# A change to a kernel

A Trainium2 kernel in raw Bass. Each change is traced through the code before it is run; then its result is given, and at the end why.

## The inputs

From the reference program:

~~~python
kernel_name = 'mk_sandwich_d1_jaxref_r8_7c907a'
~~~

The reference program's inputs, by name, type and shape:

~~~text
L0_attn_x: float32 [16, 512, 128]
L0_attn_w_qkv: float32 [384, 128]
L0_attn_b_qkv: float32 [384]
L0_attn_w_lepe: float32 [128, 1, 3]
L0_attn_b_lepe: float32 [128]
L0_ffn_gate_w: float32 [8, 128]
L0_ffn_gate_b: float32 [8]
L0_ffn_w1: float32 [8, 256, 128]
L0_ffn_b1: float32 [8, 256]
L0_ffn_w3: float32 [8, 256, 128]
L0_ffn_b3: float32 [8, 256]
L0_ffn_w2: float32 [8, 128, 128]
L0_ffn_b2: float32 [8, 128]
L0_ffn_sw1: float32 [256, 128]
L0_ffn_sb1: float32 [256]
L0_ffn_sw3: float32 [256, 128]
L0_ffn_sb3: float32 [256]
L0_ffn_sw2: float32 [128, 128]
L0_ffn_sb2: float32 [128]
~~~

## The kernel

This version passes the check below. Parts that the changes do not touch are left out, as marked.

~~~python
import concourse.bass as bass
from concourse import mybir
from contextlib import ExitStack
F32 = mybir.dt.float32
F32R = mybir.dt.float32r
BF16 = mybir.dt.bfloat16
I32 = mybir.dt.int32
U32 = mybir.dt.uint32
ALU = mybir.AluOpType
ACT = mybir.ActivationFunctionType
AX = mybir.AxisListType
P = 128
B, N, C = 16, 512, 128
H, D = 16, 8
QC = N // P
NE, TOPK, F = 8, 2, 128
EXP_ALL = NE + 1
ALPHA, LIMIT, EPS = 1.702, 7.0, 1e-5
SCALE = 1.0 / (D ** 0.5)
PARTS = 3
ROWS_QK = PARTS * PARTS * D
ROWS_ALL = ROWS_QK + PARTS
QPARTS = 2 * PARTS - 1
HALF = H // 2
# ... lines 25 to 30 stand in the diff
        self.i, self.c = i, c
    def __add__(self, k):
        return Batch(self.i, self.c + k)
    def number(self):
        return self.c if isinstance(self.i, int) else self.i * 2 + self.c
    @property
    def par(self):
        return self.c % 2
    @property
    def live(self):
        return not isinstance(self.i, int) or 0 <= self.c < B
    def done(self, per, extra=0):
        if isinstance(self.i, int):
            return self.c * per + extra
        return self.i * (2 * per) + (self.c * per + extra)
    def done_par(self, per):
        return (self.i + (self.c // 2 + 1)) * per
def due(count):
    return not isinstance(count, int) or count > 0
def attention(nc, x_in, wqkvT, chan, bv, rope_cos, rope_sin, perm, ident, X, load_weights):
    nc.disable_value_cache = True
    es = ExitStack()
    with es:
        def sb(name, shape, dt):
            return es.enter_context(nc.sbuf_tensor(name, shape, dt))
        def sem(name):
            return es.enter_context(nc.semaphore(name))
        WQKV = sb("WQKV", [P, 3 * C], F32)
        PERM = sb("PERM", [P, P], F32)
        IDF = sb("IDF", [P, P], F32)
        IDB = sb("IDB", [P, P], BF16)
        CHAN = sb("CHAN", [P, 7], F32)
        BP1 = sb("BP1", [P, 2], F32)
        BV = sb("BV", [P, C], F32)
        COS = sb("COS", [P, N], F32)
        SIN = sb("SIN", [P, N], F32)
        NHALF = sb("NHALF", [P, QC], F32)
        ST0 = sb("ST0", [P, QC, 6], F32)
        MV0 = sb("MV0", [P, QC, 2], F32)
        VE0 = sb("VE0", [P, QC], F32)
        RS0 = sb("RS0", [P, QC], F32)
        XN = sb("XN", [P, QC, C], F32)
        ST1 = sb("ST1", [P, QC, 6], F32)
# ... lines 74 to 79 stand in the diff
        MX = sb("MX", [P, QC, H], F32)
        MP = sb("MP", [P, 2, QC, PARTS, HALF], BF16)
        MR = sb("MR", [P, 2, QC, HALF], F32)
        XT = sb("XT", [P, 2, N], F32)
        EXQ = sb("EXQ", [P, 2, N], F32)
        EL = sb("EL", [P, 2, N], F32)
        ROT = sb("ROT", [P, 2, N], F32)
# ... lines 87 to 92 stand in the diff
        KS = [sb(f"KS{i}", [P, H, N], BF16) for i in range(2)]
        V = [sb(f"V{i}", [P, QC, H, VW], F32) for i in range(2)]
# ... lines 95 to 102 stand in the diff
        consts = sem("consts_loaded")
        passed = sem("passed")
        zeros_set, ones_set, lead = sem("zeros_set"), sem("ones_set"), sem("constants_set")
        x_loaded = [sem(f"x_loaded{i}") for i in range(2)]
        stats0, aggr0, eps0, rstd0, xn_ready = (sem(s) for s in ("stats0", "aggr0", "eps0", "rstd0", "xn_ready"))
        xT_psum, xT_ready = sem("xT_psum"), sem("xT_ready")
        qk_psum = [sem(f"qk_psum{w}") for w in range(2)]
        qk_exp = [sem(f"qk_exp{w}") for w in range(2)]
        qk_min = [sem(f"qk_min{w}") for w in range(2)]
        qk_elu = [sem(f"qk_elu{w}") for w in range(2)]
        rot_psum = [sem(f"rot_psum{w}") for w in range(2)]
        rot_cos = [sem(f"rot_cos{w}") for w in range(2)]
        rot_sin = [sem(f"rot_sin{w}") for w in range(2)]
        rot_sum = [sem(f"rot_sum{w}") for w in range(2)]
        part1 = [sem(f"part1_{w}") for w in range(2)]
        resid = [sem(f"resid{w}") for w in range(2)]
        part2 = [sem(f"part2_{w}") for w in range(2)]
        part3 = [sem(f"part3_{w}") for w in range(2)]
        parts_stored = [sem(f"parts_stored{w}") for w in range(2)]
        stacked = [[sem(f"stacked{p}{h}") for h in range(2)] for p in range(2)]
        s_psum = sem("s_psum")
        s_max = sem("s_max")
        mx_step = [sem(f"max_split_step{h}") for h in range(2)]
        mT_psum = sem("mT_psum")
        mT_ready = sem("mT_ready")
        m_stored = sem("m_stored")
        m_stacked = [[sem(f"m_stacked{p}{h}") for h in range(2)] for p in range(2)]
        st_psum = sem("st_psum")
        st_exp = sem("st_exp")
        pv_done = sem("pv_done")
        ot_ready = sem("ot_ready")
        oT_psum = sem("oT_psum")
        recip = sem("recip")
# ... lines 136 to 145 stand in the diff
        def misc_bank(use):
            return psM[MISC.index(use) % 2]
        READER = {"xT": (2, xT_ready, 1, 1), "mT1": (0, mT_ready, 2, 2), "q": (2, qk_elu[0], 1, 1),
                  "O3": (-1, o_norm, 4, 4), "k": (2, qk_elu[1], 1, 1), "Rq": (2, rot_sin[0], 1, 1),
                  "Rk": (2, rot_sin[1], 1, 1), "O0": (0, o_norm, 4, 1), "lepeT": (-1, y_ready, 1, 1),
                  "mT0": (1, mT_ready, 2, 1), "O1": (0, o_norm, 4, 2), "V": (1, v_ready, 1, 1),
                  "vT": (1, vT_ready, 1, 1), "O2": (0, o_norm, 4, 3)}
        def misc_freed(pe, t, use):
            n = MISC.index(use)
            for back in range(2, 2 * len(MISC), 2):
                turn, m = divmod(n - back, len(MISC))
                of, reader, per, mine = READER[MISC[m]]
                b = t + turn + of
# ... lines 159 to 164 stand in the diff
                    emit(Batch(0, c))
                with eng.Fori(0, (B - 3 - FIRST) // 2) as i:
                    emit(Batch(i, FIRST))
                    emit(Batch(i, FIRST + 1))
                for c in range(B - 3, B + 1):
                    emit(Batch(0, c))
            return loop
        block = es.enter_context(nc.Block())
        @block.sync
        def _(sp):
            def load_x(b):
                if due(before := (b + (-2)).done_par(16)):
                    sp.wait_ge(x_loaded[b.par], before)
                sp.dma_start(X[:, bass.ds(b.number() * QC, QC), :],
                             x_in[bass.ds(b.number() * QC, QC)].rearrange("q p c -> p q c")).then_inc(x_loaded[b.par], 16)
            def iteration(t):
                if (t + 3).live:
# ... lines 182 to 199 left out
            def stack(t, b, hf):
# ... lines 201 to 205 left out
                for w, S in enumerate((QS, KS)):
                    for r in range(PARTS):
                        first = 0 if w else r
                        sp.dma_start(S[b.par][24 * r:24 * r + 24, HALF * hf:HALF * hf + HALF, :],
                                     SCR[w][b.par, HALF * hf:HALF * hf + HALF, first:first + PARTS].rearrange(
                                         "h a d n -> (a d) h n")).then_inc(stacked[b.par][hf], 16)
            def send_max(b, hf):
                sp.wait_ge(mT_ready, b.done(2, hf + 1))
                sp.dma_start(SCM[b.par, hf], MT[:, hf, :]).then_inc(m_stored, 16)
                sp.wait_ge(m_stored, b.done(32, 16 * (hf + 1)))
                sp.dma_start(QS[b.par][ROWS_QK:ROWS_ALL, HALF * hf:HALF * hf + HALF, :],
                             SCM[b.par, hf].rearrange("(a h) n -> a h n", a=PARTS)).then_inc(m_stacked[b.par][hf], 16)
            everywhere(iteration)(sp)
        @block.tensor
        def _(pe):
            pe.wait_ge(consts, 16 * NCONST)
            pe.wait_ge(lead, 3)
            def scores_t(t, h, kc, k):
                if kc == 0 and h % HALF == 0:
                    hf = h // HALF
                    pe.wait_ge(stacked[t.par][hf], t.done_par(LOADS))
                    pe.wait_ge(m_stacked[t.par][hf], t.done_par(16))
                if due(before := t.done(64, k - 1)):
                    pe.wait_ge(st_exp, before)
                nc.tensor.matmul(psST[k % 2][:], KS[t.par][0:ROWS_ALL, h, kc * P:(kc + 1) * P],
                                 QS[t.par][0:ROWS_ALL, h, :], start=True, stop=True).then_inc(st_psum, 1)
# ... lines 232 to 251 stand in the diff
                pe.wait_ge(ot_ready, b.done(4, g + 1))
                m = misc_bank(use)
                for qc in range(QC):
                    last = nc.tensor.transpose(m[:, qc * P:(qc + 1) * P], OT[:, g % 2, qc * P:(qc + 1) * P], IDF[:])
                last.then_inc(oT_psum, 1)
            def misc(t, s):
                nxt, prep, prev = t + 1, t + 2, t + (-1)
                if s == 0 and prep.live:
                    misc_freed(pe, t, "xT")
                    pe.wait_ge(xn_ready, prep.done(1, 1))
                    m = misc_bank("xT")
                    for qc in range(QC):
                        last = nc.tensor.transpose(m[:, qc * P:(qc + 1) * P], XN[:, qc, :], IDF[:])
                    last.then_inc(xT_psum, 1)
                if s == 1 and t.live:
                    misc_freed(pe, t, "mT1")
                    max_transposes(t, 1, "mT1")
                if s == 2 and prep.live:
                    misc_freed(pe, t, "q")
                    project(prep, 0, "q")
                if s == 3 and prep.live:
                    misc_freed(pe, t, "k")
                    project(prep, 1, "k")
                if s == 4 and prev.live:
                    misc_freed(pe, t, "O3")
                    out_transposes(prev, 3, "O3")
                if s in (5, 6) and prep.live:
                    w = s - 5
                    use = ("Rq", "Rk")[w]
                    misc_freed(pe, t, use)
                    pe.wait_ge(qk_elu[w], prep.done(1, 1))
                    nc.tensor.matmul(misc_bank(use)[:], PERM[:], EL[:, w, :], start=True, stop=True).then_inc(rot_psum[w], 1)
                if s == 7 and t.live:
                    misc_freed(pe, t, "O0")
# ... lines 286 to 292 stand in the diff
                    last.then_inc(lepeT_psum, 1)
                if s == 9 and nxt.live:
                    misc_freed(pe, t, "mT0")
                    max_transposes(nxt, 0, "mT0")
                if s == 10 and t.live:
                    misc_freed(pe, t, "O1")
                    out_transposes(t, 1, "O1")
                if s == 11 and nxt.live:
                    misc_freed(pe, t, "V")
                    pe.wait_ge(xT_ready, nxt.done(1, 1))
                    m = misc_bank("V")
                    for kc in range(QC):
                        last = nc.tensor.matmul(m[:, kc * P:(kc + 1) * P], XT[:, nxt.par, kc * P:(kc + 1) * P],
                                                WQKV[:, 2 * C:3 * C], start=True, stop=True)
                    last.then_inc(v_psum, 1)
                if s == 12 and nxt.live:
                    misc_freed(pe, t, "vT")
# ... lines 310 to 325 left out
            def iteration(t):
                nxt, prev = t + 1, t + (-1)
                for s in range(SLOTS):
                    g, kc = divmod(s, QC)
                    for j in range(HG):
                        if t.live:
                            scores_t(t, HG * g + j, kc, 4 * s + j)
                        if nxt.live:
                            scores(nxt, s, j, 4 * s + j)
                        if j == 1:
                            if s == 0 and prev.live:
                                values(prev, SLOTS - 1)
                            if s > 0 and t.live:
                                values(t, s - 1)
                    misc(t, s)
            everywhere(iteration)(pe)
        @block.scalar
        def _(act):
            for dst, src in ((IDF[:], ident), (WQKV[:], wqkvT), (CHAN[:], chan), (PERM[:], perm),
                             (COS[:], rope_cos), (SIN[:], rope_sin), (BV[:], bv.unsqueeze(0).to_broadcast([P, C]))):
                act.dma_start(dst, src).then_inc(consts, 16)
            load_weights(act)
            act.wait_ge(consts, 16 * NCONST)
# ... lines 349 to 361 stand in the diff
                        act.wait_ge(vT_psum, before)
                    nc.scalar.activation(XT[:, prep.par, :], misc_bank("xT")[:], ACT.Copy).then_inc(xT_ready, 1)
                if s == 2 and t.live:
                    copy_max(t, 1, "mT1")
                if s in (3, 4) and prep.live:
                    w = s - 3
                    act.wait_ge(qk_psum[w], prep.done(1, 1))
                    if due(before := prep.done(1, 0)):
                        act.wait_ge(qk_elu[w], before)
                    nc.scalar.activation(EXQ[:, w, :], misc_bank("qk"[w])[:], ACT.Exp,
                                         bias=CHAN[:, w:w + 1]).then_inc(qk_exp[w], 1)
                if s in (8, 9) and prep.live:
                    w = s - 8
                    act.wait_ge(rot_sum[w], prep.done(1, 1))
                    if due(before := prep.done(16 * (PARTS if w else QPARTS), 0)):
                        act.wait_ge(parts_stored[w], before)
                    nc.scalar.activation(PT[:, w, 0, :], ROT[:, w, :], ACT.Copy).then_inc(part1[w], 1)
                if s in (10, 11) and prep.live:
                    w = s - 10
                    act.wait_ge(resid[w], prep.done(1, 1))
                    nc.scalar.activation(PT[:, w, 1, :], RES[:, w, :], ACT.Copy).then_inc(part2[w], 1)
                if s == 10 and nxt.live:
# ... lines 384 to 391 stand in the diff
                    act.wait_ge(vT_ready, nxt.done(1, 1))
                    if due(before := (nxt + (-2)).done(1, 1)):
                        act.wait_ge(lepeT_psum, before)
                    nc.scalar.activation(LP[:, nxt.par, :], VT[:, 1:N + 1], ACT.Identity,
                                         bias=CHAN[:, 6:7], scale=CHAN[:, 4:5]).then_inc(lepe_mid, 1)
            def copy_max(b, hf, use):
                act.wait_ge(mT_psum, b.done(2, hf + 1))
                if due(before := b.done(32, 16 * (hf + 1) - 32)):
                    act.wait_ge(m_stored, before)
                nc.scalar.activation(MT[:, hf, :], misc_bank(use)[0:PARTS * HALF, 0:N // 2].bitcast(BF16),
                                     ACT.Copy).then_inc(mT_ready, 1)
            def iteration(t):
                for s in range(SLOTS):
                    for j in range(HG):
                        if t.live:
                            k = 4 * s + j
                            act.wait_ge(st_psum, t.done(64, k + 1))
# ... lines 409 to 416 left out
        def _(dve):
            nc.vector.memset(VT[:], 0.0)
            for p in range(2):
                last = nc.vector.memset(V[p][:], 0.0)
            last.then_inc(zeros_set, 1)
            dve.wait_ge(zeros_set, 1)
            for p in range(2):
                last = nc.vector.memset(V[p][:, :, :, D:D + 1], 1.0)
# ... lines 425 to 427 left out
            nc.vector.tensor_scalar(BP1[:], CHAN[:, 0:2], 1.0, None, ALU.add).then_inc(lead, 1)
            dve.wait_ge(lead, 3)
            def elu(b, w):
# ... lines 431 to 437 left out
                nc.vector.scalar_tensor_tensor(out=EL[:, w, :], in0=misc_bank("qk"[w])[:], scalar=BP1[:, w:w + 1],
                                               in1=EXQ[:, w, :], op0=ALU.add, op1=ALU.max).then_inc(qk_elu[w], 1)
            def normalise(b, g, use):
                m = misc_bank(use)[:].rearrange("p (q j v) -> p q j v", q=QC, j=HG)
# ... lines 442 to 446 left out
                if g == 0:
                    if due(before := b.done(1, -1)):
                        dve.wait_ge(z_ready, before)
                y = Y[:, b.par, :, g * HG * D:(g + 1) * HG * D].rearrange("p q (j d) -> p q j d", j=HG)
                nc.vector.tensor_tensor(y, m[:, :, :, 0:D], REC[:].unsqueeze(3).to_broadcast([P, QC, HG, D]),
                                        ALU.mult).then_inc(o_norm, 1)
            def extra(t, s, j):
                nxt, prep, prev, far = t + 1, t + 2, t + (-1), t + 3
# ... lines 455 to 458 left out
                if s in (6, 7) and j == 1 and prep.live:
# ... lines 460 to 463 left out
                    nc.vector.tensor_tensor(RES[:, w, :], misc_bank(("Rq", "Rk")[w])[:], SIN[:],
                                            ALU.mult).then_inc(rot_sin[w], 1)
                if s == 8 and j == 1 and t.live:
                    normalise(t, 0, "O0")
                if s == 9 and j == 1 and prev.live:
                    dve.wait_ge(lepeT_psum, prev.done(1, 1))
                    dve.wait_ge(o_norm, prev.done(4, 4))
                    nc.vector.tensor_tensor(Y[:, prev.par], misc_bank("lepeT")[:].rearrange("p (q c) -> p q c", q=QC),
                                            Y[:, prev.par],
                                            ALU.add).then_inc(y_ready, 1)
                if s == 11 and j == 1 and t.live:
                    normalise(t, 1, "O1")
                if s == 12 and j == 3 and nxt.live:
                    dve.wait_ge(v_psum, nxt.done(1, 1))
                    if due(before := (nxt + (-1)).done(16, 0)):
                        dve.wait_ge(pv_done, before)
                    nc.vector.tensor_tensor(
                        V[nxt.par][:, :, :, 0:D],
# ... lines 482 to 528 stand in the diff
                    for qc in range(QC):
                        last = nc.vector.tensor_scalar(XN[:, qc, :], X[:, far.number() * QC + qc, :], MV0[:, qc, 0:1],
                                                       RS0[:, qc:qc + 1], ALU.subtract, ALU.mult)
                    last.then_inc(xn_ready, 1)
            def iteration(t):
                nxt = t + 1
                for s in range(SLOTS):
                    for j in range(HG):
                        if nxt.live:
                            k = 4 * s + j
                            dve.wait_ge(s_psum, nxt.done(64, k + 1))
# ... lines 540 to 546 stand in the diff
        @block.gpsimd
        def _(pool):
            for p in range(2):
                nc.gpsimd.memset(KS[p][64:96, :, :], 1.0).then_inc(ones_set, 1)
                pool.wait_ge(ones_set, p + 1)
            nc.gpsimd.memset(NHALF[:], -0.5).then_inc(lead, 1)
            pool.wait_ge(consts, 16 * NCONST)
            pool.wait_ge(lead, 3)
            def split_max(b, hf):
                m = MX[:, :, HALF * hf:HALF * hf + HALF]
                n = [MP[:, hf, :, a, :] for a in range(PARTS)]
                r = MR[:, hf]
                pool.wait_ge(s_max, b.done(64, 32 * (hf + 1)))
                if due(before := b.done(2, hf - 1)):
                    pool.wait_ge(mT_psum, before)
                pool.sem_inc(passed, 1)
                step = mx_step[hf]
                nc.gpsimd.tensor_scalar(n[0], m, -1.0, 0.0, ALU.mult, ALU.add).then_inc(step, 1)
                pool.wait_ge(step, b.done(5, 1))
                nc.gpsimd.tensor_tensor(r, m, n[0], ALU.add).then_inc(step, 1)
                pool.wait_ge(step, b.done(5, 2))
                pool.sem_inc(passed, 1)
                nc.gpsimd.tensor_scalar(n[1], r, -1.0, 0.0, ALU.mult, ALU.add).then_inc(step, 1)
                pool.wait_ge(step, b.done(5, 3))
                nc.gpsimd.tensor_tensor(r, r, n[1], ALU.add).then_inc(step, 1)
                pool.wait_ge(step, b.done(5, 4))
                pool.sem_inc(passed, 1)
                nc.gpsimd.tensor_scalar(n[2], r, -1.0, 0.0, ALU.mult, ALU.add).then_inc(step, 1)
            def rsqrt(b, MV, VE, RS, aggr, eps, rstd, free):
                pool.wait_ge(aggr, b.done(1, 1))
                pool.sem_inc(passed, 1)
                nc.gpsimd.tensor_scalar(VE[:], MV[:, :, 1], 1.0, EPS, ALU.mult, ALU.add).then_inc(eps, 1)
                pool.wait_ge(eps, b.done(1, 1))
# ... lines 580 to 589 stand in the diff
                        if due(before := prep.done(1, 0)):
                            pool.wait_ge(resid[w], before)
                        nc.gpsimd.tensor_tensor(ROT[:, w, :], EL[:, w, :], COS[:], ALU.mult).then_inc(rot_cos[w], 1)
                    for w in range(2):
                        pool.wait_ge(rot_cos[w], prep.done(1, 1))
                        pool.wait_ge(rot_sin[w], prep.done(1, 1))
                        nc.gpsimd.tensor_tensor(ROT[:, w, :], ROT[:, w, :], RES[:, w, :], ALU.add).then_inc(rot_sum[w], 1)
                if nxt.live:
                    split_max(nxt, 0)
                for w in range(2):
# ... lines 600 to 617 stand in the diff
    with es:
        def sb(name, shape, dt):
            return es.enter_context(nc.sbuf_tensor(name, shape, dt))
        def sem(name):
            return es.enter_context(nc.semaphore(name))
        LAG = 3
        HA_BUFS = 3
        WH = [sb(f"WH{m}", [P, EXP_ALL, 2, F], F32R) for m in range(2)]
        WL = [sb(f"WL{m}", [P, EXP_ALL, 2, F], F32R) for m in range(2)]
        GH = sb("GH", [P, NE], F32R)
        GL = sb("GL", [P, NE], F32R)
        GW = sb("GW", [P, NE], F32)
        GB = sb("GB", [P, NE], F32)
        IDF = sb("IDFB", [P, P], F32)
        IOTA = sb("IOTA", [P, NE], F32)
        BIAS = sb("BIAS", [P, 2, 2, EXP_ALL], F32)
        BD = sb("BD", [EXP_ALL, C], F32)
        NHALF = sb("NHALFB", [P, QC], F32)
# ... lines 636 to 666 left out
        Z = sb("ZB", [P, QC, C], F32)
        OUT = sb("OUT", [P, 2, QC, C], F32)
        RING = 6
        psH = [es.enter_context(nc.psum_tensor(f"psH{i}", [P, N], F32)) for i in range(RING)]
        psY = es.enter_context(nc.psum_tensor("psY", [P, N], F32))
        psX = es.enter_context(nc.psum_tensor("psX", [P, N], F32))
        consts, ready = sem("constsB_loaded"), sem("gate_split")
        split = sem("weights_split")
        passed = sem("passedB")
        iota_done, wh_ready = sem("iota_done"), sem("weights_high")
        stats2, aggr2, eps2, rstd2, xn_ready = (sem(s) for s in ("stats2", "aggr2", "eps2", "rstd2", "xn2_ready"))
        stats3, aggr3, eps3, rstd3, z_ready = (sem(s) for s in ("stats3", "aggr3", "eps3", "rstd3", "z3_ready"))
# ... lines 679 to 706 left out
        block = es.enter_context(nc.Block())
# ... lines 708 to 722 left out
        def _(pe):
# ... lines 724 to 754 left out
            def prepare(b, s):
                if s == 2:
                    pe.wait_ge(xn_ready, b.done(1, 1))
# ... lines 758 to 762 left out
                if s == 4:
                    pe.wait_ge(xh_ready, b.done(1, 1))
                    pe.wait_ge(xl_ready, b.done(1, 1))
                    for qc in range(QC):
                        o = psX[:, qc * NE:(qc + 1) * NE]
                        for n, (xx, ww) in enumerate(((XH, GH), (XL, GH), (XH, GL))):
# ... lines 769 to 793 left out
        def _(act):
            act.wait_ge(consts, 16 * NCONST)
            act.wait_ge(weights, 16 * 3)
            nc.scalar.activation(GH[:], GW[:], ACT.Copy).then_inc(wh_ready, 1)
            def prepare(b, s):
                if s == 2:
# ... lines 800 to 802 left out
                    nc.scalar.activation(XH[:, b.par, :], psX[:], ACT.Copy).then_inc(xh_ready, 1)
# ... lines 804 to 806 left out
                if s == EXP_ALL:
# ... lines 808 to 810 left out
                    nc.scalar.activation(CWT[:, b.par, :], psX[0:EXP_ALL, :], ACT.Copy).then_inc(cwT_ready, 1)
# ... lines 812 to 829 left out
            def weigh(b, e):
                act.wait_ge(y_psum, b.done(EXP_ALL, e + 1))
                if e == 0:
                    act.wait_ge(gate_step, b.done(GATE_STEPS, GATE_STEPS))
                    if due(before := b.done(1, -1)):
                        act.wait_ge(z_ready, before)
# ... lines 836 to 838 left out
                for qc in range(QC):
                    to = ACC[:, b.par, qc, :] if e == 0 else YW[:, e % 2, qc, :]
                    last = nc.scalar.activation(to, psY[:, qc * C:(qc + 1) * C], ACT.Copy, scale=CW[:, b.par, qc, e:e + 1])
                last.then_inc(y_read, 1)
            def iteration(t):
                nxt, prev = t + 1, t + (-1)
                for e in range(EXP_ALL):
                    if not t.live and nxt.live:
                        for m, W in enumerate((W1, W3)):
                            last = nc.scalar.activation(WH[m][:, e], W[:, e].rearrange("p (f g) -> p g f", g=2), ACT.Copy)
# ... lines 849 to 870 left out
        def _(dve):
# ... lines 872 to 877 left out
            nc.vector.tensor_tensor(GL[:], GW[:], GH[:].bitcast(F32), ALU.subtract).then_inc(ready, 1)
            def split_weights(e):
                dve.wait_ge(wh_ready, 2 + e)
                for m, W in enumerate((W1, W3)):
                    nc.vector.tensor_tensor(WL[m][:, e], W[:, e].rearrange("p (f g) -> p g f", g=2),
                                            WH[m][:, e].bitcast(F32), ALU.subtract)
                nc.vector.tensor_scalar(W2[:, e], W2[:, e], 0.5, None, ALU.mult).then_inc(split, 1)
            def prepare(b, s):
                def step(n):
                    dve.wait_ge(gate_step, b.done(GATE_STEPS, n))
                if s == (0, 0):
                    for qc in range(QC):
                        last = nc.vector.bn_stats(ST2[:, qc, :], X[:, b.number() * QC + qc, :])
                    last.then_inc(stats2, 1)
                if s == (0, 2):
                    dve.wait_ge(stats2, b.done(1, 1))
                    dve.sem_inc(passed, 1)
# ... lines 895 to 897 left out
                if s == (1, 4):
                    dve.wait_ge(rstd2, b.done(1, 1))
                    for qc in range(QC):
                        last = nc.vector.tensor_scalar(XN[:, qc, :], X[:, b.number() * QC + qc, :], MV2[:, qc, 0:1],
                                                       RS2[:, qc:qc + 1], ALU.subtract, ALU.mult)
                    last.then_inc(xn_ready, 1)
                if s == (3, 1):
                    dve.wait_ge(xh_ready, b.done(1, 1))
                    nc.vector.tensor_tensor(XL[:, b.par, :], psX[:], XH[:, b.par, :].bitcast(F32),
                                            ALU.subtract).then_inc(xl_ready, 1)
                lg = psX[:, 0:QC * NE].rearrange("p (q e) -> p q e", q=QC)
                if s == (4, 3):
                    dve.wait_ge(logits_psum, b.done(1, 1))
                    nc.vector.tensor_reduce(out=GM[:], in_=lg, axis=AX.X, op=ALU.max).then_inc(gate_step, 1)
                if s == (4, 4):
                    step(1)
                    nc.vector.tensor_tensor(GE[:], lg, GM[:].to_broadcast([P, QC, NE]), ALU.subtract).then_inc(gate_step, 1)
                if s == (5, 3):
                    dve.wait_ge(gate_exp, b.done(1, 1))
                    nc.vector.tensor_reduce(out=GS[:], in_=GE[:], axis=AX.X, op=ALU.add).then_inc(gate_step, 1)
# ... lines 918 to 920 left out
                if s == (6, 0):
                    step(4)
                    nc.vector.tensor_tensor(SC[:], GE[:], GR[:].to_broadcast([P, QC, NE]), ALU.mult).then_inc(gate_step, 1)
                if s == (6, 1):
                    step(5)
                    nc.vector.tensor_tensor(BI[:], SC[:], GB[:].unsqueeze(1).to_broadcast([P, QC, NE]),
                                            ALU.add).then_inc(gate_step, 1)
                if s == (6, 2):
                    dve.wait_ge(gate_step, b.done(GATE_STEPS, 6))
                    dve.sem_inc(passed, 1)
# ... lines 931 to 933 left out
                if s == (6, 3):
                    dve.wait_ge(gate_step, b.done(GATE_STEPS, 7))
                    dve.sem_inc(passed, 1)
# ... lines 937 to 948 left out
                if s == (7, 1):
                    step(10)
                    nc.vector.tensor_tensor(PICK[:, 0], PICK[:, 0], PICK[:, 1], ALU.add).then_inc(gate_step, 1)
                if s == (7, 2):
# ... lines 953 to 955 left out
                    nc.vector.tensor_tensor(CW[:, b.par, :, 0:NE], PICK[:, 0], SC[:], ALU.mult).then_inc(gate_step, 1)
            def products(b, e, gl):
# ... lines 958 to 963 left out
                nc.vector.scalar_tensor_tensor(out=T[:, (b.par + e) % 2, :], in0=psH[(4 * e + 2 * gl + 1) % RING][:],
                                               scalar=BIAS[:, 1, gl, e:e + 1], in1=A1[:, (b.par + e) % 2, gl, :],
                                               op0=ALU.add, op1=ALU.mult).then_inc(gl_ready, 1)
# ... lines 967 to 974 left out
            def gated(b, e):
# ... lines 976 to 978 left out
                nc.vector.scalar_tensor_tensor(out=GT[:, (b.par + e) % 2, :], in0=TH[:, (b.par + e) % 2, :], scalar=1.0, in1=G[:, (b.par + e) % 2, :],
                                               op0=ALU.add, op1=ALU.mult).then_inc(gate_done, 1)
            def complete(b):
                dve.wait_ge(y_psum, b.done(EXP_ALL, EXP_ALL))
                dve.wait_ge(summed, b.done(SUMS, SUMS))
                nc.vector.tensor_tensor(ACC[:, b.par], psY[:].rearrange("p (q c) -> p q c", q=QC), ACC[:, b.par],
                                        ALU.add).then_inc(y_read, 1)
            def finish(b, s):
# ... lines 987 to 991 left out
                if s == (3, 0):
                    dve.wait_ge(stats3, b.done(1, 1))
                    dve.sem_inc(passed, 1)
# ... lines 995 to 997 left out
                if s == (4, 2):
# ... lines 999 to 1001 left out
                    for qc in range(QC):
                        last = nc.vector.tensor_scalar(Z[:, qc, :], ACC[:, b.par, qc, :], MV3[:, qc, 0:1],
                                                       RS3[:, qc:qc + 1], ALU.subtract, ALU.mult)
                    last.then_inc(z_ready, 1)
# ... lines 1006 to 1031 left out
        def _(pool):
# ... lines 1033 to 1035 left out
            def rsqrt(b, MV, VE, RS, aggr, eps, rstd, free):
                pool.wait_ge(aggr, b.done(1, 1))
                pool.sem_inc(passed, 1)
                nc.gpsimd.tensor_scalar(VE[:], MV[:, :, 1], 1.0, EPS, ALU.mult, ALU.add).then_inc(eps, 1)
                pool.wait_ge(eps, b.done(1, 1))
                if due(before := b.done(1, 0)):
                    pool.wait_ge(free, before)
                nc.gpsimd.tensor_tensor(RS[:], VE[:], NHALF[:], ALU.pow).then_inc(rstd, 1)
            def add(b, e):
# ... lines 1045 to 1047 left out
                nc.gpsimd.tensor_tensor(ACC[:, b.par], ACC[:, b.par], YW[:, e % 2], ALU.add).then_inc(summed, 1)
            def act_out(b, e):
# ... lines 1050 to 1053 left out
                nc.gpsimd.tensor_tensor(HA[:, e % HA_BUFS, :], GT[:, (b.par + e) % 2, :], L[:, (b.par + e) % 2, :], ALU.mult).then_inc(ha_ready, 1)
            def iteration(t):
                nxt, prev = t + 1, t + (-1)
                for e in range(EXP_ALL):
# ... lines 1058 to 1061 left out
                    if e < LAG - 1 and prev.live:
                        add(prev, EXP_ALL - LAG + e)
                    if e > LAG and t.live:
                        add(t, e - LAG)
                    if e == 0 and nxt.live:
                        rsqrt(nxt, MV2, VE2, RS2, aggr2, eps2, rstd2, xn_ready)
                    if e == 3 and prev.live:
                        rsqrt(prev, MV3, VE3, RS3, aggr3, eps3, rstd3, z_ready)
                    if e == 5 and prev.live:
                        pool.wait_ge(z_ready, prev.done(1, 1))
                        if due(before := (prev + (-2)).done_par(16)):
                            pool.wait_ge(stored[prev.par], before)
                        nc.gpsimd.tensor_tensor(OUT[:, prev.par], X[:, bass.ds(prev.number() * QC, QC), :], Z[:],
                                                ALU.add).then_inc(x2_ready, 1)
            everywhere(iteration)(pool)
def build(nc, x, wqkvT, chan, bv, cos, sin, perm, ident, gate_wT, gate_b, w1T, w3T, w2T, hb, b2, out):
    ctx = ExitStack()
    with ctx:
        def sb(name, shape):
            return ctx.enter_context(nc.sbuf_tensor(name, shape, F32))
        X = sb("X", [P, B * QC, C])
# ... lines 1083 to 1085 left out
        weights = ctx.enter_context(nc.semaphore("weights_loaded"))
# ... lines 1087 to 1089 left out
        attention(nc, x, wqkvT, chan, bv, cos, sin, perm, ident, X, load_weights)
        experts(nc, gate_wT, gate_b, W1, W3, W2, weights, hb, b2, ident, X, out)
# ... lines 1092 to 1136 left out
~~~

## The check

Each version is built for the chip and then run in the instruction-level simulator with its race detector on. The run must end, and the outputs must be finite and agree with the reference within bounds. A version can fail by a data race, a semaphore race, a deadlock, NaN or inf, wrong values, a read of memory that it has not written, or a refusal by the build. The simulator fills memory that was never written with NaN and refuses most reads of bytes that still belong to an earlier tile. The race detector takes semaphore waits and drains, with what follows from them, as order. Queue order serves between TensorE's matmuls and transposes, except in the row-tile case below; on another engine it does not order a compute instruction's write after an earlier compute instruction's read, whatever the distance. It also counts as data races, when nothing orders them, two engines on one PSUM bank and 32-partition quadrant, reads included; two matmuls from different row tiles of one tiling mode into one bank and quadrant; and two Pool instructions in which different Q7 cores both read or both write the same 16 partitions, the cores being counted from each operand's start partition. A wait on an engine's compute instruction covers its earlier compute instructions. Most reads of SBUF or PSUM bytes last written under another tensor's name are refused, padding included.

## Change 1, to the kernel above

~~~diff
--- before.py
+++ after.py
@@ -25,6 +25,8 @@
 HG = 4
 VW = 32
 FIRST = 3
+S_BANKS = 3
+TILES = H * QC
 SLOTS = H
 class Batch:
     def __init__(self, i, c):
@@ -74,6 +76,7 @@
         MV1 = sb("MV1", [P, QC, 2], F32)
         VE1 = sb("VE1", [P, QC], F32)
         RS1 = sb("RS1", [P, QC], F32)
+        SH1 = sb("SH1", [P, QC], F32)
         Y = sb("Y", [P, 2, QC, C], F32)
         Z = sb("Z", [P, QC, C], F32)
         REC = sb("REC", [P, QC, HG], F32)
@@ -87,6 +90,7 @@
         RES = sb("RES", [P, 2, N], F32)
         PT = sb("PT", [P, 2, PARTS, N], BF16)
         VT = sb("VT", [P, N + 2], F32)
+        TAP = sb("TAP", [P, N], F32)
         LP = sb("LP", [P, 2, N], F32)
         MT = sb("MT", [PARTS * HALF, 2, N], BF16)
         QS = [sb(f"QS{i}", [P, H, N], BF16) for i in range(2)]
@@ -95,8 +99,8 @@
         PR = sb("PR", [P, 2, HG, N], F32)
         OT = sb("OT", [P, 2, N], F32)
         psST = [es.enter_context(nc.psum_tensor(f"psST{i}", [P, N], F32)) for i in range(2)]
-        psS = [es.enter_context(nc.psum_tensor(f"psS{i}", [P, N], F32)) for i in range(2)]
-        psPV = [es.enter_context(nc.psum_tensor(f"psPV{i}", [P, N], F32)) for i in range(2)]
+        psS = [es.enter_context(nc.psum_tensor(f"psS{i}", [P, N], F32)) for i in range(S_BANKS)]
+        psPV = es.enter_context(nc.psum_tensor("psPV", [P, N], F32))
         psM = [es.enter_context(nc.psum_tensor(f"psM{i}", [P, N], F32)) for i in range(2)]
         SCR = [nc.dram_tensor(f"scratch_parts{w}", [2, H, QPARTS, D, N], BF16, kind="Internal").ap() for w in range(2)]
         SCM = nc.dram_tensor("scratch_max", [2, 2, PARTS * HALF, N], BF16, kind="Internal").ap()
@@ -136,10 +140,11 @@
         o_norm = sem("o_norm")
         v_psum, v_ready = sem("v_psum"), sem("v_ready")
         vT_psum, vT_ready = sem("vT_psum"), sem("vT_ready")
-        lepe_mid, lepe_left, lepe_ready = sem("lepe_mid"), sem("lepe_left"), sem("lepe_ready")
+        lepe_mid = sem("lepe_mid")
+        tap_ready, tap_added = sem("tap_ready"), sem("tap_added")
         lepeT_psum, y_ready = sem("lepeT_psum"), sem("y_ready")
-        stats1, aggr1, eps1, rstd1, z_ready, x1_ready = (
-            sem(s) for s in ("stats1", "aggr1", "eps1", "rstd1", "z_ready", "x1_ready"))
+        stats1, aggr1, eps1, rstd1, shift1, z_ready, x1_ready = (
+            sem(s) for s in ("stats1", "aggr1", "eps1", "rstd1", "shift1", "z_ready", "x1_ready"))
         NCONST = 7
         LOADS = 3 * 16 * 2
         MISC = ["xT", "mT1", "q", "k", "O3", "Rq", "Rk", "O0", "lepeT", "mT0", "O1", "V", "vT", "O2"]
@@ -159,6 +164,10 @@
                 if b.live:
                     pe.wait_ge(reader, b.done(per, mine))
                     return
+        def s_bank(k):
+            return psS[1 if k == TILES - 1 else k % S_BANKS]
+        def s_before(k):
+            return {0: -4, 1: -1, 2: -2, TILES - 1: TILES - 3}.get(k, k - S_BANKS)
         def everywhere(emit):
             def loop(eng):
                 for c in range(-3, FIRST):
@@ -232,20 +241,20 @@
             def scores(b, h, qc, k):
                 if qc == 0 and h % HALF == 0:
                     pe.wait_ge(stacked[b.par][h // HALF], b.done_par(LOADS))
-                if due(before := b.done(64, k - 1)):
+                if due(before := b.done(TILES, s_before(k) + 1)):
                     pe.wait_ge(s_max, before)
-                nc.tensor.matmul(psS[k % 2][:], QS[b.par][0:ROWS_QK, h, qc * P:(qc + 1) * P],
+                nc.tensor.matmul(s_bank(k)[:], QS[b.par][0:ROWS_QK, h, qc * P:(qc + 1) * P],
                                  KS[b.par][0:ROWS_QK, h, :], start=True, stop=True).then_inc(s_psum, 1)
             def values(b, s):
                 g, kc = divmod(s, QC)
                 if s == 0:
                     pe.wait_ge(v_ready, b.done(1, 1))
                 if kc == 0:
-                    if due(before := b.done(4, g - 1)):
+                    if due(before := b.done(4, g)):
                         pe.wait_ge(ot_ready, before)
                 pe.wait_ge(st_exp, b.done(64, 4 * s + 4))
                 for j in range(HG):
-                    last = nc.tensor.matmul(psPV[g % 2][VW * j:VW * j + VW, :], V[b.par][:, kc, HG * g + j, :],
+                    last = nc.tensor.matmul(psPV[VW * j:VW * j + VW, :], V[b.par][:, kc, HG * g + j, :],
                                             PR[:, s % 2, j, :], start=(kc == 0), stop=(kc == QC - 1))
                 last.then_inc(pv_done, 1)
             def out_transposes(b, g, use):
@@ -286,7 +295,7 @@
                     out_transposes(t, 0, "O0")
                 if s == 8 and prev.live:
                     misc_freed(pe, t, "lepeT")
-                    pe.wait_ge(lepe_ready, prev.done(1, 1))
+                    pe.wait_ge(tap_added, prev.done(2, 2))
                     m = misc_bank("lepeT")
                     for qc in range(QC):
                         last = nc.tensor.transpose(m[:, qc * P:(qc + 1) * P], LP[:, prev.par, qc * P:(qc + 1) * P], IDF[:])
@@ -349,13 +358,13 @@
             act.wait_ge(lead, 3)
             def extra(t, s):
                 nxt, prep, prev = t + 1, t + 2, t + (-1)
-                if s in (1, 5, 9, 13):
-                    b, g = (prev, 3) if s == 1 else (t, s // 4 - 1)
+                if s in (0, 4, 8, 12):
+                    b, g = (prev, 3) if s == 0 else (t, s // 4 - 1)
                     if b.live:
                         act.wait_ge(pv_done, b.done(16, 4 * g + 4))
                         if due(before := b.done(4, g - 1)):
                             act.wait_ge(oT_psum, before)
-                        nc.scalar.activation(OT[:, g % 2, :], psPV[g % 2][:], ACT.Copy).then_inc(ot_ready, 1)
+                        nc.scalar.activation(OT[:, g % 2, :], psPV[:], ACT.Copy).then_inc(ot_ready, 1)
                 if s == 1 and prep.live:
                     act.wait_ge(xT_psum, prep.done(1, 1))
                     if due(before := (prep + (-2)).done(1, 1)):
@@ -384,8 +393,8 @@
                     copy_max(nxt, 0, "mT0")
                 if s == 13 and nxt.live:
                     act.wait_ge(vT_psum, nxt.done(1, 1))
-                    if due(before := nxt.done(1, 0)):
-                        act.wait_ge(lepe_ready, before)
+                    if due(before := nxt.done(2, 0)):
+                        act.wait_ge(tap_added, before)
                     nc.scalar.activation(VT[:, 1:N + 1], misc_bank("vT")[:], ACT.Identity,
                                          bias=CHAN[:, 2:3]).then_inc(vT_ready, 1)
                 if s == 14 and nxt.live:
@@ -482,47 +491,33 @@
                         misc_bank("V")[:].rearrange("p (q h d) -> p q h d", q=QC, h=H),
                         BV[:].rearrange("p (h d) -> p h d", h=H).unsqueeze(1).to_broadcast([P, QC, H, D]),
                         ALU.add).then_inc(v_ready, 1)
-                if s == 15 and j == 2 and nxt.live:
-                    dve.wait_ge(lepe_mid, nxt.done(1, 1))
-                    nc.vector.scalar_tensor_tensor(out=LP[:, nxt.par, :], in0=VT[:, 0:N], scalar=CHAN[:, 3:4],
-                                                   in1=LP[:, nxt.par, :], op0=ALU.mult, op1=ALU.add).then_inc(lepe_left, 1)
-                if s == 0 and j == 1 and t.live:
-                    dve.wait_ge(lepe_left, t.done(1, 1))
-                    nc.vector.scalar_tensor_tensor(out=LP[:, t.par, :], in0=VT[:, 2:N + 2], scalar=CHAN[:, 5:6],
-                                                   in1=LP[:, t.par, :], op0=ALU.mult, op1=ALU.add).then_inc(lepe_ready, 1)
                 if s == 15 and j == 1 and t.live:
                     normalise(t, 2, "O2")
-                if s == 9 and j == 3 and prev.live:
+                if s == 10 and j == 1 and prev.live:
                     dve.wait_ge(y_ready, prev.done(1, 1))
                     for qc in range(QC):
                         last = nc.vector.bn_stats(ST1[:, qc, :], Y[:, prev.par, qc, :])
                     last.then_inc(stats1, 1)
-                if s == 10 and j == 1 and prev.live:
+                if s == 11 and j == 3 and prev.live:
                     dve.wait_ge(stats1, prev.done(1, 1))
+                    if due(before := prev.done(1, 0)):
+                        dve.wait_ge(z_ready, before)
                     dve.sem_inc(passed, 1)
                     for qc in range(QC):
                         last = nc.vector.bn_aggr(MV1[:, qc, :], ST1[:, qc, :])
                     last.then_inc(aggr1, 1)
-                if s == 12 and j == 1 and prev.live:
-                    dve.wait_ge(rstd1, prev.done(1, 1))
-                    if due(before := prev.done(1, 0)):
-                        dve.wait_ge(x1_ready, before)
-                    for qc in range(QC):
-                        last = nc.vector.tensor_scalar(Z[:, qc, :], Y[:, prev.par, qc, :], MV1[:, qc, 0:1], RS1[:, qc:qc + 1],
-                                                       ALU.subtract, ALU.mult)
-                    last.then_inc(z_ready, 1)
-                if s == 13 and j == 1 and far.live:
+                if s == 2 and j == 1 and far.live:
                     dve.wait_ge(x_loaded[far.par], far.done_par(16))
                     for qc in range(QC):
                         last = nc.vector.bn_stats(ST0[:, qc, :], X[:, far.number() * QC + qc, :])
                     last.then_inc(stats0, 1)
-                if s == 13 and j == 3 and far.live:
+                if s == 3 and j == 2 and far.live:
                     dve.wait_ge(stats0, far.done(1, 1))
                     dve.sem_inc(passed, 1)
                     for qc in range(QC):
                         last = nc.vector.bn_aggr(MV0[:, qc, :], ST0[:, qc, :])
                     last.then_inc(aggr0, 1)
-                if s == 15 and j == 0 and far.live:
+                if s == 13 and j == 2 and far.live:
                     dve.wait_ge(rstd0, far.done(1, 1))
                     if due(before := far.done(1, 0)):
                         dve.wait_ge(xT_psum, before)
@@ -540,7 +535,7 @@
                             if s % HALF == 0 and j == 0:
                                 if due(before := nxt.done(5, 0)):
                                     dve.wait_ge(mx_step[s // HALF], before)
-                            nc.vector.tensor_reduce(out=MX[:, j, s:s + 1], in_=psS[k % 2][:], axis=AX.X,
+                            nc.vector.tensor_reduce(out=MX[:, j, s:s + 1], in_=s_bank(k)[:], axis=AX.X,
                                                     op=ALU.max).then_inc(s_max, 1)
                         extra(t, s, j)
             everywhere(iteration)(dve)
@@ -580,10 +575,24 @@
                 if due(before := b.done(1, 0)):
                     pool.wait_ge(free, before)
                 nc.gpsimd.tensor_tensor(RS[:], VE[:], NHALF[:], ALU.pow).then_inc(rstd, 1)
+            def lepe(b):
+                pool.wait_ge(lepe_mid, b.done(1, 1))
+                for tap, (first, w) in enumerate(((0, 3), (2, 5))):
+                    if due(before := b.done(2, tap)):
+                        pool.wait_ge(tap_added, before)
+                    pool.sem_inc(passed, 1)
+                    nc.gpsimd.tensor_scalar(TAP[:], VT[:, first:first + N], CHAN[:, w:w + 1], 0.0, ALU.mult,
+                                            ALU.add).then_inc(tap_ready, 1)
+                    pool.wait_ge(tap_ready, b.done(2, tap + 1))
+                    nc.gpsimd.tensor_tensor(LP[:, b.par, :], LP[:, b.par, :], TAP[:], ALU.add).then_inc(tap_added, 1)
             def iteration(t):
                 nxt, prep, prev, far = t + 1, t + 2, t + (-1), t + 3
                 if t.live:
                     split_max(t, 1)
+                if far.live:
+                    rsqrt(far, MV0, VE0, RS0, aggr0, eps0, rstd0, xn_ready)
+                if t.live:
+                    lepe(t)
                 if prep.live:
                     for w in range(2):
                         pool.wait_ge(qk_elu[w], prep.done(1, 1))
@@ -600,18 +609,29 @@
                     if prep.live:
                         pool.wait_ge(part1[w], prep.done(1, 1))
                         nc.gpsimd.tensor_tensor(RES[:, w, :], ROT[:, w, :], PT[:, w, 0, :], ALU.subtract).then_inc(resid[w], 1)
-                    if w == 0 and prev.live:
-                        rsqrt(prev, MV1, VE1, RS1, aggr1, eps1, rstd1, z_ready)
                 if prep.live:
                     for w in range(2):
                         pool.wait_ge(part2[w], prep.done(1, 1))
                         nc.gpsimd.tensor_tensor(PT[:, w, 2, :], RES[:, w, :], PT[:, w, 1, :], ALU.subtract).then_inc(part3[w], 1)
                 if prev.live:
+                    rsqrt(prev, MV1, VE1, RS1, aggr1, eps1, rstd1, z_ready)
+                    pool.wait_ge(rstd1, prev.done(1, 1))
+                    nc.gpsimd.tensor_tensor(SH1[:], MV1[:, :, 0], RS1[:], ALU.mult).then_inc(shift1, 1)
+                    pool.wait_ge(shift1, prev.done(2, 1))
+                    pool.sem_inc(passed, 1)
+                    nc.gpsimd.tensor_scalar(SH1[:], SH1[:], -1.0, 0.0, ALU.mult, ALU.add).then_inc(shift1, 1)
+                    pool.wait_ge(shift1, prev.done(2, 2))
+                    if due(before := prev.done(1, 0)):
+                        pool.wait_ge(x1_ready, before)
+                    pool.wait_ge(y_ready, prev.done(1, 1))
+                    pool.sem_inc(passed, 1)
+                    for qc in range(QC):
+                        last = nc.gpsimd.tensor_scalar(Z[:, qc, :], Y[:, prev.par, qc, :], RS1[:, qc:qc + 1],
+                                                       SH1[:, qc:qc + 1], ALU.mult, ALU.add)
+                    last.then_inc(z_ready, 1)
                     pool.wait_ge(z_ready, prev.done(1, 1))
                     x = X[:, bass.ds(prev.number() * QC, QC), :]
                     nc.gpsimd.tensor_tensor(x, x, Z[:], ALU.add).then_inc(x1_ready, 1)
-                if far.live:
-                    rsqrt(far, MV0, VE0, RS0, aggr0, eps0, rstd0, xn_ready)
             everywhere(iteration)(pool)
 def experts(nc, gate_wT, gate_b, W1, W3, W2, weights, HB, B2, ident, X, out):
     es = ExitStack()
~~~

### Trace

1. The hunks, in order.
- Constants `S_BANKS = 3`, `TILES = 64`.
- New SBUF `SH1` [P,4] F32 and `TAP` [P,512] F32.
- PSUM: `psS` goes from 2 to 3 tensors, `psPV` from 2 to 1.
- Semaphores: `lepe_left` and `lepe_ready` go; `tap_ready`, `tap_added`, `shift1` come.
- New helpers `s_bank` and `s_before`.
- PE: `scores` uses them; `values` waits `ot_ready` for `done(4, g)`; lepeT waits `tap_added`.
- ACT: the OT copy moves from slots 1,5,9,13 to 0,4,8,12; the VT write waits `tap_added`.
- DVE: both lepe ops and the Z op go; stats1, aggr1, stats0, aggr0 and XN change slots; aggr1 gains a `z_ready` wait.
- Pool: gains `lepe`, SH1 and Z; `rsqrt(far)` moves up and `rsqrt(prev)` moves down.

2. PSUM space. psST 2 + psS 3 + psPV 1 + psM 2 = 8 banks of 2 KiB, exactly the eight that exist.

3. SBUF space, in bytes per partition, small tensors padded to 32.
- X 32768. W1 and W3 2×9216 and W2 4608: their declarations are left out, so these sizes come from their uses. Running total 55808.
- WQKV 1536, PERM 512, IDF 512, IDB 256, CHAN 32, BP1 32, BV 512, COS and SIN 4096: 63296.
- NHALF 32, ST0 96, MV0/VE0/RS0 96, XN 2048: 65568.
- ST1 96, MV1/VE1/RS1/SH1 128, Y 4096, Z 2048, REC 64: 72000.
- MX 256, MP 384, MR 256, XT/EXQ/EL/ROT 16384: 89280.
- RES 4096, PT 6144, VT 2080, TAP 2048, LP 4096, MT 2048: 109792.
- QS and KS 65536, V 16384, PR 16384, OT 4096: 212192.
- The Trainium skill ("SBUF — State Buffer") gives about 208 KiB usable, 224 less 16. It fits with about 600 bytes left. Semaphores grow by one and stay below the 256 on the core, of which some are reserved.

4. Does the three-bank rotation keep each previous reader?
- Tiles 60, 61, 62, 63 use banks 0, 1, 2, 1. The next batch's 0, 1, 2, 3 use 0, 1, 2, 0.
- k=63 follows 61: `s_before` is 61, wait 64b+62.
- k=0 follows 60 of the earlier batch: -4, wait 64b-3. k=1 follows 63: -1, wait 64b. k=2 follows 62: -2, wait 64b-1.
- k=30 follows 27: wait 64b+28.
- For b=0 the first three waits are -3, 0 and -1, so none is due. DVE reads the same `s_bank(k)`. Every overwrite waits for its exact reader.

5. Can one psPV bank race or block?
- The last matmuls of group g are issued at slot 4g+4, j=1, and `act.wait_ge(pv_done, b.done(16, 4 * g + 4))` precedes the copy.
- Group g+1 starts at slot 4g+5 and waits `ot_ready` ≥ 4b+g+1, which is the copy of group g. Batch t's g=0, at slot 1, waits 4t, the copy of prev's group 3 in ACT slot 0.
- Could ACT's copy at slot 4 stop PE from reaching its values? At slot 4, j=1, PE needs `st_exp` ≥ 16 for scores_t and for values 3. Those exps belong to slots 0 to 3, so ACT has done them already.
- OT reuse: slot 8 (g=1) waits prev's O3, PE slot 4; slot 12 (g=2) waits O0, slot 7; slot 0 (g=3) waits O1, slot 10. All are earlier. No cycle.

6. Lepe on Pool.
- `lepe(t)` waits `lepe_mid`, raised by ACT in iteration t-1 slot 14, after its VT write. VT's zero edges come from the DVE memset before `lead`, and Pool waits `lead` 3. Pool also waits `consts` for CHAN.
- The taps pair VT[0:N] with CHAN 3 and VT[2:] with CHAN 5, as the removed ops did.
- TAP is rewritten after `tap_added` ≥ 2b, then ≥ 2b+1, so the earlier add has finished reading it. Each add waits `tap_ready`. The second add reads LP after `tap_added` 2b+1.
- ACT's next VT write waits 2·nxt = 2(t+1), both adds of t. PE waits `prev.done(2, 2)`. ACT's write to LP still waits `lepeT_psum` of nxt-2.
- SBUF fp32 operands and a [P,1] scalar on all 128 partitions keep each Q7 core on its own 16.

7. Could the moved `rsqrt(far)` stall `lepe`, and so ACT slot 13? It needs aggr0 at DVE slot 3. PE through slot 3 needs from Pool only `split_max(t, 1)`, for mT1, and that is issued first. So Pool gets through.

8. The stats0 chain at its new slots.
- ST0 rewrite: DVE waited `rstd0` of the earlier batch at slot 13, which follows aggr0.
- MV0 rewrite at slot 3 against XN's read at slot 13 of the previous iteration. At t=-2 no `s_psum` wait helps, since nxt=-1 is not live. The `stats0` wait does: its bn_stats comes after XN on DVE, so the wait covers XN. Pool's MV0 read is covered by `rstd0`.
- XN is rewritten after `xT_psum` far.done(1,0), PE slot 0 of the same iteration.
- `x_loaded[far.par]` is now waited at slot 2. SP's body after `if (t + 3).live:` is left out; SP's printed waits ahead of that load concern ACT work and SP's own DMAs of earlier iterations, so nothing printed closes a cycle.

9. Z on Pool.
- rsqrt(prev) → `rstd1` wait → SH1 = mean·rs → `shift1` 2b+1 → negate → 2b+2 → Z = Y·rs - mean·rs. This is algebraically the old result.
- Z's rewrite waits `x1_ready` for b. Y is read after `y_ready`. The SH1 and RS1 rewrites follow the wait on the previous `z_ready`.
- MV1, now read by Pool twice, is rewritten by DVE at slot 11 only after `z_ready` prev.done(1,0).
- ST1's rewrite follows the `y_ready` wait, which covers the older bn_aggr.
- Y's rewrite in `normalise` g=0 waits `z_ready` b-1, i.e. batch b-2. That Z was computed by Pool after `aggr1`, so DVE's bn_stats read is covered too.

10. What did the removed DVE waits order besides lepe and Z?
- `lepe_left` at slot 0 also covered O2's read of REC before O3 rewrites it. PE's mT1 bank wait names O2's `o_norm` before O3's transposes, so O3's `oT_psum` wait still carries that order.
- At t=16 mT1 is not live. Lines 442 to 446, inside `normalise`, are left out. At t=15 the passing version had O1→O2 with nxt and far dead and no other covering wait, so those lines themselves must order REC.

11. The tail. At t=16, Pool's prev=15 section needs `aggr1` at DVE slot 11, which needs lepeT at PE slot 8 and `tap_added` 32, raised at t=15. All are reached. In the `Fori` (t = 3 to 12) far stays at most 15.

12. Weighing. No fault was found. The riskiest new access is DVE's bn_aggr into MV1 while Pool still reads it for SH1; `dve.wait_ge(z_ready, before)` closes it. Next are the irregular `s_before` entries, closed by the count in step 4. The thin SBUF margin and the left-out lines leave some doubt. The forecast is that the version passes.

Verdict before the run: it passes the check (chance of passing: 87 in 100).

### Result

The version passed the check.

## Why change 1 passed

A near version failed with a data race:

~~~text
RaceCondition: Single-core race (core 0)
WRITE(MV1) without proper synchronization with prior op READ(MV1) which is Pool instruction #519, but this WRITE is only synchronized with Pool instructions through #518.
Prior Instruction I-11407 :  PL TensorScalarPtr out=[dt.float32@VE1_set:[[4, 128], [1, 4]]] in=[dt.float32@MV1_set+1:[[8, 128], [2, 4]], 1, 0.00001] op0=AluOpType.mult reverse0=False op1=AluOpType.add reverse1=False apply_transpose=False is_tensor_scalar_addr=False is_scalar_tensor_tensor=False is_tensor_tensor_scan=False negate_second_output=False  update:S[eps1]++1
[cut]
~~~

From that version to this one:

~~~diff
--- before.py
+++ after.py
@@ -501,4 +501,6 @@
                 if s == 11 and j == 3 and prev.live:
                     dve.wait_ge(stats1, prev.done(1, 1))
+                    if due(before := prev.done(1, 0)):
+                        dve.wait_ge(z_ready, before)
                     dve.sem_inc(passed, 1)
                     for qc in range(QC):
@@ -608,6 +610,4 @@
                         pool.wait_ge(part1[w], prep.done(1, 1))
                         nc.gpsimd.tensor_tensor(RES[:, w, :], ROT[:, w, :], PT[:, w, 0, :], ALU.subtract).then_inc(resid[w], 1)
-                    if w == 0 and prev.live:
-                        rsqrt(prev, MV1, VE1, RS1, aggr1, eps1, rstd1, z_ready)
                 if prep.live:
                     for w in range(2):
@@ -615,4 +615,5 @@
                         nc.gpsimd.tensor_tensor(PT[:, w, 2, :], RES[:, w, :], PT[:, w, 1, :], ALU.subtract).then_inc(part3[w], 1)
                 if prev.live:
+                    rsqrt(prev, MV1, VE1, RS1, aggr1, eps1, rstd1, z_ready)
                     pool.wait_ge(rstd1, prev.done(1, 1))
                     nc.gpsimd.tensor_tensor(SH1[:], MV1[:, :, 0], RS1[:], ALU.mult).then_inc(shift1, 1)
~~~

MV1 is the weak place. The old DVE Z op waited on `rstd1`, so the next `bn_aggr` followed Pool's reads of MV1; moving Z to Pool removed that wait. DVE now has `dve.wait_ge(z_ready, before)` with `prev.done(1, 0)`. This count comes after Pool's `VE` and `SH1` reads of the previous batch.

In live iterations `normalise` g=0, at slot 8, already waits `z_ready` for t-1, the same count. At t=16 `t` is dead and that wait is absent. DVE then reaches Pool through `lepeT_psum`, behind which PE waited `tap_added` 32, the last add of `lepe(15)`. In the near version the next Pool compute instruction at t=15 is `rsqrt(prev)` for batch 14, since `prep`, `nxt` and `far` are dead.

That fits the message: the write is ordered through Pool #518, and the unordered read #519 is the `VE1` op on MV1. The message does not name the writer, but `bn_aggr` is the only write of MV1 in the printed code, and batch 15's is the only one that `normalise` does not cover. The added wait closes the pair. At t=15 the `rsqrt` move leaves Pool's order unchanged, so it bears nothing on this race; the move alone was not run.

The deciding rule, from the check's terms and the message: a wait, with the chain of waits behind it, covers another engine only up to the last instruction of that engine that it names.

On a chip. No chip run of this version is shown, and a pass in the simulator leaves that open.

The trace in hindsight. The forecast was right. Step 9 decided it: it named Pool's reads of MV1 and the `z_ready` wait at `prev.done(1,0)`, and step 12 ranked the MV1 write riskiest, which is the write that raced in the near version; step 12 paired it with the `SH1` read, while the message names the earlier `VE1` read. The trace did not say that this wait is needed only at t=16, `normalise` g=0 holding the same count earlier.

Recounted: 212192 bytes with about 600 left, eight PSUM banks, the `s_before` waits, `tap_added` 32.

Step 3 inferred the W1, W3 and W2 sizes from uses. Step 10 rested on left-out lines of `normalise` for REC, and step 8 on the left-out SP body. The pass settles these doubts for the build and the simulator.

To carry over. When an op moves to another engine, list what its removed wait ordered for other buffers, here MV1. Check the last iteration too, where the guarded op whose wait covers the same pair may be dead.
